# A change to a kernel

A Trainium2 kernel in raw Bass. Each change is traced through the code before it is run; then its result is given, and at the end why.

## The inputs

The reference program's inputs, by name, type and shape:

~~~text
L0_attn_x: float32 [2, 1024, 512]
L0_attn_w_qkv: float32 [512, 768]
L0_attn_w_o: float32 [512, 512]
L0_ffn_W_up: float32 [512, 512]
L0_ffn_gate_w: float32 [4, 512]
L0_ffn_expert_bias: float32 [4]
L0_ffn_lora_A: float32 [4, 8, 512]
L0_ffn_lora_B: float32 [4, 512, 8]
L1_attn_Wq: float32 [512, 512]
L1_attn_Wk: float32 [128, 512]
L1_attn_Wv: float32 [128, 512]
L1_attn_Wo: float32 [512, 512]
L1_ffn_gate_q: int32 [1792, 512]
L1_ffn_gate_absmax: float32 [14336]
L1_ffn_up_q: int32 [1792, 512]
L1_ffn_up_absmax: float32 [14336]
L1_ffn_down_q: int32 [512, 1792]
L1_ffn_down_absmax: float32 [14336]
~~~

## The kernel

This version passes the check below. Parts that the changes do not touch are left out, as marked.

~~~python
from contextlib import ExitStack
import concourse.bass as bass
from concourse import mybir
F32 = mybir.dt.float32
BF16 = mybir.dt.bfloat16
I32 = mybir.dt.int32
ALU = mybir.AluOpType
ACT = mybir.ActivationFunctionType
AX = mybir.AxisListType
P = 128
T = 2048
D = 512
KC = D // P
NT = T // P
SEQ = 1024
NB = SEQ // P
H, KV, HD = 32, 8, 16
HALF = HD // 2
QK = (H + KV) * HD
QKV = QK + KV * HD
RB = QK // P
NE, NR = 4, 8
M = 1792
MC = M // P
TOP = 128
WINDOW = 8
WAVES = 32
NEG = -1.0e30
TAKEN = -3.0e38
NTILE = 2 * NB
SCOL = [P * j * (j + 1) // 2 for j in range(NB + 1)]
TB = 4
TW = T // TB
DQ = M // 4
CREDIT = 64
ONE_DMA = 16
POOL_JOINS = 4
def kernel_program(nc, poly, x, wqkv0, wo0, wup, gate_lora, expert_bias, lora_b, wqkv1, wo1,
                   gate_q, gate_am, up_q, up_am, down_q, down_am,
                   rope_cos, rope_sin, ident, causal, quantile, kappa, out):
    qkT = [nc.dram_tensor(f"qkT_{l}", [3, 2, QK, SEQ], BF16, kind="Internal").ap() for l in (0, 1)]
    v_d = [nc.dram_tensor(f"v_rows_{l}", [2, SEQ, KV * HD], F32, kind="Internal").ap() for l in (0, 1)]
    o_d = [nc.dram_tensor(f"attended_{l}", [WAVES, SEQ, 2 * HD], F32, kind="Internal").ap() for l in (0, 1)]
    xT_d = nc.dram_tensor("xT_rows", [P, KC, T], F32, kind="Internal").ap()
    w_d = nc.dram_tensor("gate_up_weights", [2, KC, P, M], F32, kind="Internal").ap()
    wd_d = nc.dram_tensor("down_weights", [MC, P, D], F32, kind="Internal").ap()
    ctx = ExitStack()
    with ctx:
        sems = {}
        def sem(name):
            if name not in sems:
                sems[name] = ctx.enter_context(nc.semaphore(name))
            return sems[name]
        def sb(c, name, shape, dt=F32):
            return c.enter_context(nc.sbuf_tensor(name, shape, dt))
        resid = sb(ctx, "resid", [P, NT, D])
        identf = sb(ctx, "identf", [P, P])
        identb = sb(ctx, "identb", [P, P], BF16)
        fold = sb(ctx, "fold", [P, HD])
        causalf = sb(ctx, "causalf", [P, P])
        causalb = sb(ctx, "causalb", [P, P], BF16)
        banks = ctx.enter_context(nc.psum_tensor("banks", [P, 8, 512], F32))
        def stand_alone(eng):
            eng.wait_ge(sem("started"), 1)
        def credit_dma(eng, *names):
            for n in names:
                eng.sem_inc(sem(n), ONE_DMA)
        def credit(eng, l, *names):
            for n in names:
                eng.sem_inc(sem(f"{n}_{l}"), CREDIT)
        def barrier(eng, n):
            own = "pool_phase_ended" if eng is nc.gpsimd else "phase_ended"
            eng.drain().then_inc(sem(own), 1)
            eng.wait_ge(sem("phase_ended"), 4 * n)
            if n >= POOL_JOINS:
                eng.wait_ge(sem("pool_phase_ended"), n - POOL_JOINS + 1)
        def token_tile(i):
            return resid[:, bass.ds(i, 1), :].rearrange("p a n -> p (a n)")
        def over_tiles(eng, body):
            for seq in range(2):
                with eng.Fori(0, NB // 2 - seq) as t:
                    for k in range(2):
                        body(t * 2 + (k + seq * NB), t * 2 + k, seq, k, False)
            for k in range(2):
                body(NT - 2 + k, NB - 2 + k, 1, k, k == 1)
        def over_waves(eng, wave):
            with eng.Fori(0, WAVES // 2 - 1) as t:
                for k in range(2):
                    wave(t * 2 + k, k, 2)
            wave(WAVES - 2, 0, 1)
            wave(WAVES - 1, 1, 0)
        def project_buffers(c, l):
            b = {}
# ... lines 94 to 125 left out
        QKV_PS = banks[:, 0:2, :].rearrange("p a n -> p (a n)")
        UP_PS = banks[:, 2, :]
        TX_PS = banks[:, 3, :].rearrange("p (c n) -> p c n", c=KC)
        TR_PS = banks[:, 4:6, :].rearrange("p a n -> p (a n)")[:, 0:QK].rearrange("p (c n) -> p c n", c=RB)
        GL_PS = banks[:, 6, 0:NE + NE * NR]
        ZT_PS = banks[0:NE * NR, 7, 0:P]
        N_WEIGHTS = [9, 3]
        N_STORES = [4, 5]
        def slot_stores(l, i, k):
            return (i - k) * 8 * N_STORES[l]
        def project_sync(eng, l, b, wqkv):
            def s(n):
                return sem(f"{n}_{l}")
# ... lines 139 to 142 left out
            if l == 0:
                for k in range(2):
                    eng.dma_start(b["xin", k][:, :], x[k * P:(k + 1) * P, :]).then_inc(s(f"x_in{k}"), 16)
                loads += [(identf[:, :], ident), (causalf[:, :], causal),
                          (b["wup"][:, :, :], wup.rearrange("(c p) n -> p c n", p=P)),
                          (b["gl"][:, :, :], gate_lora.rearrange("(c p) n -> p c n", p=P)),
                          (b["lb"][:, :], lora_b),
                          (b["bias"][:, :], expert_bias.to_broadcast([P, NE]))]
            for dst, src in loads:
                eng.dma_start(dst, src).then_inc(s("weights_in"), 16)
            def body(i, pos, seq, k, last):
                eng.wait_ge(sem(f"parts_ready_{l}"), CREDIT + i + 1)
                stand_alone(eng)
                for part in range(3):
                    dst = qkT[l][part, seq].rearrange("(c p) t -> p c t", p=P)
                    eng.dma_start(dst[:, :, bass.ts(pos, P)], b["parts", k][:, part]).then_inc(s(f"stored{k}"), 16)
                if l == 1:
                    eng.wait_ge(sem(f"xT_ready_{l}"), CREDIT + i + 1)
                    stand_alone(eng)
                eng.wait_ge(sem(f"qkv_free_{l}"), CREDIT + i + 1)
                stand_alone(eng)
                eng.dma_start(v_d[l][seq][bass.ts(pos, P), :], b["v", k][:, :]).then_inc(s(f"stored{k}"), 16)
                if l == 1:
                    eng.dma_start(xT_d[:, :, bass.ts(i, P)], b["xT", k][:, :, :]).then_inc(s(f"stored{k}"), 16)
                elif not (isinstance(i, int)):
                    eng.wait_ge(sem("x_used_0"), CREDIT + i + 1)
                    stand_alone(eng)
                    eng.dma_start(b["xin", k][:, :], x[bass.ts(i + 2, P), :]).then_inc(s(f"x_in{k}"), 16)
            over_tiles(eng, body)
            for k in range(2):
                eng.wait_ge(sem(f"stored{k}_{l}"), ONE_DMA + slot_stores(l, NT + k, k))
        def project_tensor(pe, l, b):
            def transpose_x(i, k):
                pe.wait_ge(sem(f"xn_ready_{l}"), CREDIT + i + 1)
                for c in range(KC):
                    mm = nc.tensor.transpose(TX_PS[:, c, :], b["xn", k][:, c * P:(c + 1) * P], identf[:, :])
                mm.then_inc(sem(f"x_transposed_{l}"), 1)
            credit(pe, l, "x_transposed", "qkv_done", "gl_done", "r_transposed", "z_transposed", "up_done")
            pe.wait_ge(sem(f"weights_in_{l}"), 16 * N_WEIGHTS[l])
            transpose_x(0, 0)
            def body(i, pos, seq, k, last):
                pe.wait_ge(sem(f"xT_ready_{l}"), CREDIT + i + 1)
                pe.wait_ge(sem(f"qkv_free_{l}"), CREDIT + i)
# ... lines 186 to 213 left out
        def project_scalar(act, l, b):
            def head(i, k):
                act.wait_ge(sem(f"var_ready_{l}"), CREDIT + i + 1)
                nc.scalar.activation(b["sd", k][:, :], b["mv", k][:, 1:2], ACT.Sqrt,
                                     bias=b["eps"][:, :]).then_inc(sem(f"sd_ready_{l}"), 1)
            def copy_x(i, k):
                act.wait_ge(sem(f"x_transposed_{l}"), CREDIT + i + 1)
                nc.scalar.activation(b["xT", k][:, :, :], TX_PS, ACT.Copy).then_inc(sem(f"xT_ready_{l}"), 1)
# ... lines 222 to 224 left out
            copy_x(0, 0)
            def body(i, pos, seq, k, last):
                if not last:
                    head(i + 1, 1 - k)
# ... lines 229 to 239 left out
        def project_vector(v, l, b):
# ... lines 241 to 272 left out
            norm(0, 0)
            def body(i, pos, seq, k, last):
                if not last:
                    norm(i + 1, 1 - k)
                v.wait_ge(sem(f"qkv_done_{l}"), CREDIT + i + 1)
# ... lines 278 to 281 left out
                x1, x2 = hv[:, :, 0, :], hv[:, :, 1, :]
                cos = b["cos"][:, bass.ds(pos, 1), :].to_broadcast([P, H + KV, HALF])
                sin = b["sin"][:, bass.ds(pos, 1), :].to_broadcast([P, H + KV, HALF])
                for n, (src, tab) in enumerate(((x1, cos), (x2, sin), (x1, sin), (x2, cos))):
                    dve.tensor_tensor(b["t", n][:, :, :], src, tab, ALU.mult)
# ... lines 287 to 294 left out
                if l == 0:
# ... lines 296 to 309 left out
                    dve.tensor_tensor(b["zm", k][:, :].rearrange("p (e r) -> p e r", e=NE),
                                      GL_PS[:, NE:].rearrange("p (e r) -> p e r", e=NE),
                                      b["oh"][:, :].rearrange("p (e a) -> p e a", a=1).to_broadcast([P, NE, NR]),
                                      ALU.mult).then_inc(sem("zm_ready_0"), 1)
                v.wait_ge(sem(f"part1_ready_{l}"), CREDIT + i + 1)
# ... lines 315 to 324 left out
            over_tiles(v, body)
        def dequantise(eng, e, q, am, res, sign, mag, acc):
            def op(*a):
                e.tensor_scalar(*a)
                eng.drain()
            def op2(*a):
                e.tensor_tensor(*a)
                eng.drain()
            op(mag, q, 1.0, -7.5, ALU.mult, ALU.add)
            op(sign, mag, 2.0, 1.0, ALU.mult, ALU.mult)
            op(sign, sign, 1.0, -1.0, ALU.min, ALU.max)
            op2(mag, mag, sign, ALU.mult)
            op(mag, mag, 1.0, -4.0, ALU.mult, ALU.add)
            for y, co in ((acc, poly[0]), (res, poly[1])):
                op(y, mag, co[0], co[1], ALU.mult, ALU.add)
                for c in co[2:]:
                    op2(y, y, mag, ALU.mult)
                    op(y, y, 1.0, c, ALU.mult, ALU.add)
            op2(acc, acc, sign, ALU.mult)
            op2(res, res, acc, ALU.add)
            op2(res, res, am, ALU.mult)
        def dequantise_gate_up(pool, b):
            nc.gpsimd.memset(b["token"][:, :], 0.0)
            pool.drain()
            for m, (q_d, am_d) in enumerate(((gate_q, gate_am), (up_q, up_am))):
                with pool.Fori(0, KC) as c:
                    for u in range(4):
                        k, n = u % 2, (c + m * KC) * 2 + u // 2
                        cols = slice(u * DQ, (u + 1) * DQ)
                        pool.dma_start(b["q", k][:, :], q_d[bass.ts(c, P), cols]).then_inc(sem(f"dq_moved{k}"), 16)
                        for h in range(2):
                            pool.dma_start(b["am", k][64 * h:64 * h + 64, :],
                                           am_d[bass.ds(c * 2 + h, 1), cols].to_broadcast([64, DQ])
                                           ).then_inc(sem(f"dq_moved{k}"), 16)
                        pool.wait_ge(sem(f"dq_moved{k}"), n * 64 + 48)
                        nc.gpsimd.tensor_tensor(b["token"][:, :], b["token"][:, :], b["token"][:, :], ALU.mult)
                        dequantise(pool, nc.gpsimd, b["q", k][:, :], b["am", k][:, :], b["res", k][:, :],
                                   b["sign"][:, :], b["mag"][:, :], b["acc"][:, :])
                        pool.dma_start(w_d[m][bass.ds(c, 1), :, cols].rearrange("a p n -> (a p) n"),
                                       b["res", k][:, :]).then_inc(sem(f"dq_moved{k}"), 16)
            for k in range(2):
                pool.wait_ge(sem(f"dq_moved{k}"), 64 * 4 * KC)
        def attend_buffers(c, l):
            b = {}
            for k in range(2):
                b["K", k] = sb(c, f"K{l}{k}", [P, SEQ], BF16)
                b["Q", k] = sb(c, f"Q{l}{k}", [P, 2, SEQ], BF16)
                b["V", k] = sb(c, f"V{l}{k}", [P, NB, 32])
                b["O", k] = sb(c, f"O{l}{k}", [P, NB, 2 * HD])
                b["OT", k] = sb(c, f"OT{l}{k}", [P, 4, P])
                b["sum", k] = sb(c, f"sum{l}{k}", [P, 2, NB])
                b["rsum", k] = sb(c, f"rsum{l}{k}", [P, 2, NB])
                b["PT", k] = sb(c, f"PT{l}{k}", [P, NB, P])
                b["nmax", k] = sb(c, f"nmax{l}{k}", [P, 2, NB])
                b["P", k] = sb(c, f"P{l}{k}", [P, SEQ])
            b["zeroV"] = sb(c, f"zeroV{l}", [P, 32])
            if l == 1:
                for k in range(2):
                    b["S", k] = sb(c, f"S{k}", [P, 2, SCOL[NB]])
                    for n in STATE:
                        b[n, k] = sb(c, f"{n}{k}", [P, 2, NB])
                    b["junk", k] = sb(c, f"junk{k}", [P, SEQ], BF16)
                for n in [f"{e}{n}" for e in "pv" for n in range(1, 9)] + ["theta", "half", "minus", "cols"]:
                    b[n] = sb(c, n, [P, 2, NB])
                for k in range(3):
                    b["Y", k] = sb(c, f"Y{k}", [P, SEQ])
                b["E"] = sb(c, "E", [P, SCOL[NB]])
                b["top8"] = sb(c, "top8", [P, 2, NB, 8])
                b["pick"] = sb(c, "pick", [P, 2, NB, 8])
                b["iota8"] = sb(c, "iota8", [P, 8])
                b["dw_q"] = sb(c, "dw_q", [P, D // 2], I32)
                for n in ("am", "res", "sign", "mag", "acc"):
                    b[f"dw_{n}"] = sb(c, f"dw_{n}", [P, D // 2])
                b["token"] = sb(c, "token", [P, 1])
                b["after"] = sb(c, "after", [P, 2, NB, 8])
                b["settled"] = sb(c, "settled", [P, 2, NB])
                b["open"] = sb(c, "open", [P, 32])
                b["openT"] = sb(c, "openT", [P, 32])
                b["row"] = sb(c, "row", [P, 1])
                b["any"] = sb(c, "any", [1, 1], I32)
                b["quant"] = sb(c, "quant", [P, NB])
                b["kappa"] = sb(c, "kappa", [P, NB])
            return b
        STATE = ("max", "ssq", "t", "nt", "cnt", "lo", "clo", "hi", "chi", "kap", "blo", "bhi")
        def width(j):
            return P * (j + 1)
        ACT_PASSES = 4 * 2 * (NB - 1) + NB - 1
        def s_ps(n):
            return banks[:, 2 * (n % 2):2 * (n % 2) + 2, :].rearrange("p a n -> p (a n)")
        def pt_ps(m):
            return banks[:, 4 + m % 2, :].rearrange("p (c q) -> p c q", c=4)
        OT_PS = banks[:, 6, :].rearrange("p (a q) -> p a q", a=4)
        OQ_PS = banks[:, 7, 0:4 * HD].rearrange("p (a d) -> p a d", a=4)
        HALVES = [1 if j < 4 else 2 for j in range(NB)]
        PT_AT = [sum((HALVES * 2)[:n]) for n in range(NTILE + 1)]
        PT_WAVE = PT_AT[NTILE]
        def attend_sync(eng, l, b):
            def s(n):
                return sem(f"{n}_{l}")
            credit_dma(eng, f"o_out0_{l}", f"o_out1_{l}")
            if l == 1:
                eng.dma_start(b["quant"][:, :], quantile).then_inc(sem("tables_in"), 16)
                eng.dma_start(b["kappa"][:, :], kappa).then_inc(sem("tables_in"), 16)
            with eng.Fori(0, 2) as q:
                with eng.Fori(0, KV) as g:
                    for k in range(2):
                        w = (q * KV + g) * 2 + k
                        eng.wait_ge(sem(f"s_done_{l}"), CREDIT + (w - 1) * NTILE)
                        stand_alone(eng)
                        for part in range(3):
                            rows = qkT[l][part][bass.ds(q, 1)].rearrange("a r t -> (a r) t")
                            kr = rows[bass.ds(g * HD + H * HD, HD), :]
                            qr = rows[bass.ds(g * 4 * HD + k * 2 * HD, 2 * HD), :].rearrange("(h d) t -> d h t", d=HD)
                            for rep in range(3 if part < 2 else 2):
                                at = (3 * part + rep) * HD
# ... lines 440 to 443 left out
                        stand_alone(eng)
                        vr = v_d[l][bass.ds(q, 1)].rearrange("a (c p) d -> (a p) c d", p=P)
                        eng.dma_start(b["V", k][:, :, 0:HD], vr[:, :, bass.ds(g * HD, HD)]).then_inc(s(f"v_in{k}"), 16)
            for k in range(2):
                eng.wait_ge(sem(f"o_out{k}_{l}"), ONE_DMA + 16 * WAVES // 2)
        def attend_tensor(pe, l, b):
            def scores(n, k, w):
                r, j = divmod(n, NB)
                if n == 0:
                    pe.wait_ge(sem(f"qk_in{k}_{l}"), (w - k + 2) * 128)
                ps = s_ps(n)
                pe.wait_ge(sem(("p_ready_0", "s_stored_1")[l]), CREDIT + w * NTILE + (n - 1))
                for lo in range(0, width(j), 512):
                    hi = min(lo + 512, width(j))
                    nc.tensor.matmul(ps[:, lo:hi], b["Q", k][:, r, j * P:(j + 1) * P], b["K", k][:, lo:hi],
                                     start=True, stop=(hi != width(j)))
                nc.tensor.matmul(ps[:, j * P:(j + 1) * P], identb[:, :], causalb[:, :],
                                 start=False, stop=True).then_inc(sem(f"s_done_{l}"), 1)
            def turn(n, k, w):
                pe.wait_ge(sem(f"p_ready_{l}"), CREDIT + w * NTILE + (n + 1))
                j = n % NB
                for h in range(HALVES[j]):
                    m = PT_AT[n] + h
                    pe.wait_ge(sem(f"pt_used{m % 2}_{l}"), CREDIT + w * (PT_WAVE // 2) + m // 2)
                    for c in range(min(4, j + 1 - 4 * h)):
                        at = (4 * h + c) * P
                        mm = nc.tensor.transpose(pt_ps(m)[:, c, :], b["P", n % 2][:, at:at + P], identf[:, :])
                    mm.then_inc(sem(f"turned_{l}"), 1)
# ... lines 472 to 487 left out
            def rows(m, w):
                pe.wait_ge(sem(f"ot_copied_{l}"), CREDIT + w * 4 + (m + 1))
                pe.wait_ge(sem(f"oq_read_{l}"), CREDIT + w * 4 + m)
                for a in range(4):
                    mm = nc.tensor.matmul(OQ_PS[:, a, :], b["OT", m % 2][:, a, :], fold[:, :], start=True, stop=True)
                mm.then_inc(sem(f"rows_done_{l}"), 1)
            def wave(w, k, left):
                if l == 1 and left == 2:
                    for n in range(2):
                        scores(n, k, w + 2)
                for n in range(NTILE):
                    if l == 0 and n + 2 < NTILE:
                        scores(n + 2, k, w)
                    elif l == 0 and left:
                        scores(n + 2 - NTILE, 1 - k, w + 1)
                    turn(n, k, w)
                    if n > 0:
                        values(n - 1, k, w)
                    if n % 4 == 1 and n > 1:
                        rows(n // 4 - 1, w)
                    if l == 1 and left == 2 and 0 < n < NTILE - 1:
                        scores(n + 1, k, w + 2)
                values(NTILE - 1, k, w)
                rows(3, w)
# ... lines 512 to 521 left out
        def pt_copy(eng, copy, l, b, n, w, h):
            m = PT_AT[n] + h
            blocks = min(4, n % NB + 1 - 4 * h)
            eng.wait_ge(sem(f"turned_{l}"), CREDIT + w * PT_WAVE + (m + 1))
            eng.wait_ge(sem(f"value_done_{l}"), CREDIT + w * NTILE + (n - 1))
            copy(b["PT", n % 2][:, 4 * h:4 * h + blocks, :], pt_ps(m)[:, 0:blocks, :]).then_inc(
                sem(f"pt_used{m % 2}_{l}"), 1)
        def attend_scalar(act, l, b):
            def copy(dst, src):
                return nc.scalar.activation(dst, src, ACT.Copy)
            def ot_copy(m, w):
                act.wait_ge(sem(f"value_done_{l}"), CREDIT + w * NTILE + (4 * m + 4))
                act.wait_ge(sem(f"rows_done_{l}"), CREDIT + w * 4 + (m - 1))
                copy(b["OT", m % 2][:, :, :], OT_PS).then_inc(sem(f"ot_copied_{l}"), 1)
            def store(k, w):
                act.wait_ge(sem(f"o_ready_{l}"), CREDIT + w * 4 + 4)
                act.dma_start(o_d[l][bass.ds(w, 1)].rearrange("a (c p) d -> (a p) c d", p=P),
                              b["O", k][:, :, :]).then_inc(sem(f"o_out{k}_{l}"), 16)
            def exp0(n, k, w):
                r, j = divmod(n, NB)
                act.wait_ge(sem("max_ready_0"), CREDIT + w * NTILE + (n + 1))
                before = PT_AT[n - 1] if n >= 2 else PT_AT[n + NTILE - 1] - PT_WAVE
                act.wait_ge(sem("turned_0"), CREDIT + w * PT_WAVE + before)
                nc.scalar.activation(b["P", n % 2][:, 0:width(j)], s_ps(n)[:, 0:width(j)], ACT.Exp,
                                     bias=b["nmax", k][:, r, j:j + 1],
                                     accum_out=b["sum", k][:, r, j:j + 1]).then_inc(sem("p_ready_0"), 1)
            def wave0(w, k, left):
                for n in range(NTILE):
                    if n + 1 < NTILE:
                        exp0(n + 1, k, w)
                    elif left:
                        exp0(0, 1 - k, w + 1)
                    if HALVES[n % NB] == 2:
                        pt_copy(act, copy, l, b, n, w, 1)
                    if n % 4 == 0 and n > 0:
                        ot_copy(n // 4 - 1, w)
                ot_copy(3, w)
                store(k, w)
            NJ = NB - 1
            PASS = 2 * NJ
            def square(n, k, w):
                r, j = divmod(n, NB)
                if j:
                    act.wait_ge(sem("s_stored_1"), CREDIT + w * NTILE + (n + 1))
                    one(k, w, 0, r, j, ACT.Square, j * P, "ssq", None)
            def one(k, w, p, r, j, func, cols, result, bias):
                n = p * PASS + r * NJ + j - 1
                act.wait_ge(sem("act_pass_1"), CREDIT + w * ACT_PASSES + (n - 1))
                x = SCOL[j]
                more = {"bias": bias} if bias is not None else {}
                nc.scalar.activation(b["junk", (n + k) % 2][:, 0:cols], b["S", k][:, r, x:x + cols], func,
                                     accum_out=b[result, k][:, r, j:j + 1], **more).then_inc(sem("act_pass_1"), 1)
            def signs(k, w, rnd):
                for r in range(2):
                    act.wait_ge(sem("t_ready_1"), CREDIT + (w * 3 + rnd) * 2 + (r + 1))
                    for j in range(1, NB):
                        one(k, w, rnd + 1, r, j, ACT.Sign, width(j), "cnt", b["nt", k][:, r, j:j + 1])
            def signs4(n, k, w):
                if 0 < n < NB:
                    if n == 1:
                        act.wait_ge(sem("t4_ready_1"), CREDIT + w * 2 + 1)
                    one(k, w, 4, 0, n, ACT.Sign, width(n), "cnt", b["nt", k][:, 0, n:n + 1])
            def exp1(n, k, w):
                r, j = divmod(n, NB)
                act.wait_ge(sem("max_ready_1"), CREDIT + w + 1)
                act.wait_ge(sem("p_ready_1"), CREDIT + w * NTILE + (n - NB + 1))
                x = SCOL[j]
                nc.scalar.activation(b["E"][:, x:x + width(j)], b["S", k][:, r, x:x + width(j)], ACT.Exp,
                                     bias=b["nmax", k][:, r, j:j + 1]).then_inc(sem("e_ready_1"), 1)
# ... lines 591 to 635 left out
        def bracket(eng, e, b, tmp, k, rs, signed):
            target = TOP - 3.5
            up, down, dlo, dclo, dhi, dchi, move, step = (b[f"{tmp}{n}"][:, rs, 1:NB] for n in range(1, 9))
            c = {n: b[n, k][:, rs, 1:NB] for n in STATE}
            ts, tt = e.tensor_scalar, e.tensor_tensor
            cnt = b["cnt", k][:, signed, 1:NB]
            tt(cnt, cnt, b["cols"][:, signed, 1:NB], ALU.add)
            eng.drain()
            tt(cnt, cnt, b["half"][:, signed, 1:NB], ALU.mult)
            eng.drain()
            ts(up, c["cnt"], TOP + 0.25, None, ALU.is_gt)
            ts(down, c["cnt"], TOP - WINDOW + 0.75, None, ALU.is_lt)
            ts(step, c["cnt"], 1.0, -target, ALU.mult, ALU.add)
            ends = ((dlo, c["t"], c["lo"], up), (dclo, c["cnt"], c["clo"], up),
                    (dhi, c["t"], c["hi"], down), (dchi, c["cnt"], c["chi"], down))
            for d, new, old, _ in ends:
                tt(d, new, old, ALU.subtract)
# ... lines 653 to 656 left out
            tt(c["blo"], c["blo"], up, ALU.add)
            tt(c["bhi"], c["bhi"], down, ALU.add)
            tt(move, up, down, ALU.add)
            eng.drain()
            for d, _, old, _ in ends:
# ... lines 662 to 665 left out
            tt(span, c["hi"], c["lo"], ALU.subtract)
            tt(counts, c["clo"], c["chi"], ALU.subtract)
            tt(off, c["lo"], c["t"], ALU.subtract)
            ts(ahead, c["clo"], 1.0, -target, ALU.mult, ALU.add)
            eng.drain()
            ts(both, both, 1.0, 1.0, ALU.min, ALU.mult)
            tt(span, span, ahead, ALU.mult)
            ts(counts, counts, 1.0, 1.0, ALU.max, ALU.mult)
            tt(off, off, step, ALU.subtract)
            eng.drain()
            if eng is nc.gpsimd:
                tt(counts, counts, b["minus"][:, rs, 1:NB], ALU.pow)
            else:
                e.reciprocal(counts, counts)
            eng.drain()
            tt(span, span, counts, ALU.mult)
            eng.drain()
            tt(span, span, off, ALU.add)
            eng.drain()
            tt(span, span, both, ALU.mult)
            eng.drain()
            tt(step, step, span, ALU.add)
            eng.drain()
            tt(step, step, move, ALU.mult)
            eng.drain()
            tt(c["t"], c["t"], step, ALU.add)
            eng.drain()
            if eng is nc.gpsimd:
                ts(c["nt"], c["t"], -1.0, None, ALU.mult)
                eng.drain()
        def attend_gpsimd(pool, b):
            g = nc.gpsimd
            PASS = 2 * (NB - 1)
            credit(pool, 1, "t_ready", "t4_ready")
            g.memset(b["token"][:, :], 0.0)
            g.memset(b["half"][:, :, :], 0.5)
            g.memset(b["minus"][:, :, :], -1.0)
            for j in range(1, NB):
                g.memset(b["cols"][:, :, j:j + 1], float(width(j)))
            pool.drain()
            pool.wait_ge(sem("att_consts_1"), 1)
            pool.wait_ge(sem("tables_in"), 32)
            def load_down(c, k):
                cols = slice(k * D // 2, (k + 1) * D // 2)
                pool.dma_start(b["dw_q"][:, :], down_q[bass.ts(c, P), cols]).then_inc(sem("dw_moved"), 16)
                for h in range(2):
                    pool.dma_start(b["dw_am"][64 * h:64 * h + 64, :],
                                   down_am[bass.ds(c * 2 + h, 1), cols].to_broadcast([64, D // 2])
                                   ).then_inc(sem("dw_moved"), 16)
            def down(c, k):
                w = c * 2 + k
                pool.wait_ge(sem("dw_moved"), w * 64 + 48)
                g.tensor_tensor(b["token"][:, :], b["token"][:, :], b["token"][:, :], ALU.mult)
                dequantise(pool, g, *(b[f"dw_{n}"][:, :] for n in ("q", "am", "res", "sign", "mag", "acc")))
                pool.dma_start(wd_d[bass.ds(c, 1), :, k * D // 2:(k + 1) * D // 2].rearrange("a p n -> (a p) n"),
                               b["dw_res"][:, :]).then_inc(sem("dw_moved"), 16)
            def wave(w, k):
                for r in range(2):
                    rs = slice(r, r + 1)
                    pool.wait_ge(sem("act_pass_1"), CREDIT + w * ACT_PASSES + (r + 1) * (NB - 1))
                    stand_alone(pool)
                    u1 = b["p1"][:, rs, 1:NB]
                    g.tensor_tensor(u1, b["ssq", k][:, rs, 1:NB], b["half"][:, rs, 1:NB], ALU.pow)
                    for n in ("blo", "bhi", "lo", "hi", "clo", "chi"):
                        g.memset(b[n, k][:, rs, 1:NB], 0.0)
                    pool.drain()
                    for name, tab in (("t", "quant"), ("kap", "kappa")):
                        g.tensor_tensor(b[name, k][:, rs, 1:NB], u1,
                                        b[tab][:, 1:NB].rearrange("p (a n) -> p a n", a=1), ALU.mult)
                    pool.drain()
                    g.tensor_scalar(b["nt", k][:, rs, 1:NB], b["t", k][:, rs, 1:NB], -1.0, None, ALU.mult)
                    pool.drain()
                    pool.sem_inc(sem("t_ready_1"), 1)
                for rnd in range(3):
                    for r in range(2):
                        pool.wait_ge(sem("act_pass_1"), CREDIT + w * ACT_PASSES + (rnd + 1) * PASS + (r + 1) * (NB - 1))
                        stand_alone(pool)
                        bracket(pool, g, b, "p", k, slice(r, r + 1), slice(r, r + 1))
                        if rnd < 2:
                            pool.sem_inc(sem("t_ready_1"), 1)
                        else:
                            pool.sem_inc(sem("t4_ready_1"), 1)
            with pool.Fori(0, MC) as t:
                for k in range(2):
                    load_down(t, k)
                    wave(t * 2 + k, k)
                    down(t, k)
            with pool.Fori(MC, WAVES // 2) as t:
                for k in range(2):
                    wave(t * 2 + k, k)
            pool.wait_ge(sem("dw_moved"), 64 * 2 * MC)
        def attend_vector(v, l, b):
            dve = nc.vector
            def out_rows(m, k, w):
                r, j0 = (4 * m) // NB, (4 * m) % NB
                v.wait_ge(sem(f"rows_done_{l}"), CREDIT + w * 4 + (m + 1))
                if l == 0:
                    v.wait_ge(sem("p_ready_0"), CREDIT + w * NTILE + (4 * m + 4))
                dve.reciprocal(b["rsum", k][:, r, j0:j0 + 4], b["sum", k][:, r, j0:j0 + 4])
                v.drain()
                if m == 0:
                    v.wait_ge(sem(f"o_out{k}_{l}"), ONE_DMA + (w - k) * 8)
                dve.tensor_tensor(b["O", k][:, j0:j0 + 4, r * HD:(r + 1) * HD], OQ_PS,
                                  b["rsum", k][:, r, j0:j0 + 4].rearrange("p (a o) -> p a o", o=1).to_broadcast([P, 4, HD]),
                                  ALU.mult)
                v.drain().then_inc(sem(f"oq_read_{l}"), 1)
                v.sem_inc(sem(f"o_ready_{l}"), 1)
            for k in range(2):
                dve.memset(b["V", k][:, :, HD:32], 0.0)
            dve.memset(b["zeroV"][:, :], 0.0)
            if l == 0:
                credit(v, l, "max_ready", "oq_read", "o_ready", "pt_used0")
                v.drain().then_inc(sem("att_consts_0"), 1)
                def maxes(n, k, w):
                    r, j = divmod(n, NB)
                    v.wait_ge(sem("s_done_0"), CREDIT + w * NTILE + (n + 1))
                    dve.tensor_reduce(b["nmax", k][:, r, j:j + 1], s_ps(n)[:, 0:width(j)], AX.X, ALU.max,
                                      negate=True).then_inc(sem("max_ready_0"), 1)
                def wave0(w, k, left):
                    for n in range(NTILE):
                        if n + 2 < NTILE:
                            maxes(n + 2, k, w)
                        elif left:
                            maxes(n + 2 - NTILE, 1 - k, w + 1)
                        pt_copy(v, dve.tensor_copy, l, b, n, w, 0)
                        if n % 4 == 1 and n > 1:
                            out_rows(n // 4 - 1, k, w)
                    out_rows(3, k, w)
# ... lines 794 to 803 left out
            def store_scores(n, k, w):
                r, j = divmod(n, NB)
                x = SCOL[j]
                v.wait_ge(sem("s_done_1"), CREDIT + w * NTILE + (n + 1))
                dve.tensor_scalar(b["S", k][:, r, x:x + width(j)], s_ps(n)[:, 0:width(j)], 1.0, None, ALU.mult,
                                  ALU.max, accum_out=b["max", k][:, r, j:j + 1]).then_inc(sem("s_stored_1"), 1)
            def end_store(k):
                v.drain()
                dve.tensor_scalar(b["nmax", k][:, :, :], b["max", k][:, :, :], -1.0, None, ALU.mult)
                v.drain().then_inc(sem("max_ready_1"), 1)
# ... lines 814 to 832 left out
            def choose(k):
# ... lines 834 to 836 left out
                def each(ap):
                    return ap.rearrange("p (a n) -> p a n", n=1).to_broadcast([P, NB - 1, 8])
                dve.tensor_scalar(u1, c["cnt"], -1.0, TOP - 1.0, ALU.mult, ALU.add)
                dve.tensor_scalar(u2, c["cnt"], float(TOP), None, ALU.is_equal)
# ... lines 841 to 843 left out
                for r in range(2):
                    dve.tensor_tensor(pick[:, r, 1:NB, :],
                                      b["iota8"][:, :].rearrange("p (a n) -> p a n", a=1).to_broadcast([P, NB - 1, 8]),
                                      each(b["v1"][:, r, 1:NB]), ALU.is_equal)
                dve.tensor_tensor(u2, u2, c["t"], ALU.mult)
# ... lines 849 to 883 left out
            def select(k, w):
                left_open = v.value_load(b["any"][:, :], min_val=0, max_val=1)
                with v.If(left_open > 0):
                    v.wait_ge(sem("e_ready_1"), CREDIT + w * NTILE + NB)
                    for r in range(2):
# ... lines 889 to 903 left out
            def count4(k, w):
                v.wait_ge(sem("t4_ready_1"), CREDIT + w * 2 + 2)
                for j in range(1, NB):
                    if j % 3 == 1 and j > 1:
                        v.drain()
                    dve.tensor_scalar(b["Y", j % 3][:, 0:width(j)], b["S", k][:, 1, SCOL[j]:SCOL[j] + width(j)],
                                      b["t", k][:, 1, j:j + 1], None, ALU.is_ge, ALU.add,
                                      accum_out=b["cnt", k][:, 1, j:j + 1])
                v.drain()
                v.wait_ge(sem("act_pass_1"), CREDIT + (w + 1) * ACT_PASSES)
                bracket(v, dve, b, "v", k, slice(0, 2), slice(0, 1))
# ... lines 915 to 921 left out
                    dve.scalar_tensor_tensor(b["P", n % 2][:, 0:width(j)], b["S", k][:, r, x:x + width(j)],
                                             b["theta"][:, r, j:j + 1], b["E"][:, x:x + width(j)],
                                             ALU.is_ge, ALU.mult,
                                             accum_out=b["sum", k][:, r, j:j + 1]).then_inc(sem("p_ready_1"), 1)
# ... lines 926 to 933 left out
            def wave1(w, k, left):
                count4(k, w)
                window(k, w)
                choose(k)
                select(k, w)
                products(k, w, left)
                out_rows(3, k, w)
                if left == 2:
                    end_store(k)
# ... lines 943 to 947 left out
        def output_buffers(c, l):
            b = {}
            for k in range(2):
                b["o", k] = sb(c, f"o{l}{k}", [P, D])
                b["oT", k] = sb(c, f"oT{l}{k}", [P, KC, P])
                b["res", k] = sb(c, f"res{l}{k}", [P, D])
            b["wo"] = sb(c, f"wo{l}", [P, KC, D])
            return b
        def ot_bank(k):
            return banks[:, k, :].rearrange("p (c n) -> p c n", c=KC)
        def output_sync(eng, l, b, wo):
# ... lines 959 to 961 left out
            def load(pos, seq, k):
                src = o_d[l][seq * (WAVES // 2):(seq + 1) * (WAVES // 2), bass.ts(pos, P), :]
                eng.dma_start(b["o", k][:, :].rearrange("p (w d) -> p w d", d=2 * HD),
                              src.rearrange("w p d -> p w d")).then_inc(sem(f"o_in{k}_{l}"), 16)
            def store(i, k):
                if l == 1:
                    eng.wait_ge(sem("y_added_1"), CREDIT + i + 1)
                    stand_alone(eng)
                    eng.dma_start(out[bass.ts(i, P), :], b["res", k][:, :]).then_inc(sem(f"out{k}"), 16)
            for k in range(2):
                load(k, 0, k)
            for seq in range(2):
                with eng.Fori(0, NB // 2 - 1) as t:
                    for k in range(2):
                        i = t * 2 + (k + seq * NB)
# ... lines 977 to 989 left out
        def output_tensor(pe, l, b):
            def turn(i, k):
                pe.wait_ge(sem(f"o_in{k}_{l}"), (i - k) * 8 + 16)
                pe.wait_ge(sem(f"oT_ready_{l}"), CREDIT + i - 1)
                for c in range(KC):
                    mm = nc.tensor.transpose(ot_bank(k)[:, c, :], b["o", k][:, c * P:(c + 1) * P], identf[:, :])
                mm.then_inc(sem(f"o_turned_{l}"), 1)
            credit(pe, l, "o_turned", "y_done")
            pe.wait_ge(sem(f"wo_in_{l}"), 16)
            turn(0, 0)
            def body(i, pos, seq, k, last):
                if not last:
                    turn(i + 1, 1 - k)
                pe.wait_ge(sem(f"oT_ready_{l}"), CREDIT + i + 1)
                pe.wait_ge(sem(f"y_added_{l}"), CREDIT + i - 1)
                for c in range(KC):
                    mm = nc.tensor.matmul(banks[:, 2 + k, :], b["oT", k][:, c, :], b["wo"][:, c, :],
                                          start=(c == 0), stop=(c == KC - 1))
                mm.then_inc(sem(f"y_done_{l}"), 1)
            over_tiles(pe, body)
        def output_scalar(act, l, b):
            credit(act, l, "oT_ready")
            def body(i, pos, seq, k, last):
                act.wait_ge(sem(f"o_turned_{l}"), CREDIT + i + 1)
                act.wait_ge(sem(f"y_done_{l}"), CREDIT + i - 1)
                nc.scalar.activation(b["oT", k][:, :, :], ot_bank(k), ACT.Copy).then_inc(sem(f"oT_ready_{l}"), 1)
            over_tiles(act, body)
        def output_vector(v, l, b):
            credit(v, l, "y_added")
            def body(i, pos, seq, k, last):
                v.wait_ge(sem(f"y_done_{l}"), CREDIT + i + 1)
                if l == 1:
                    v.wait_ge(sem(f"out{k}"), ONE_DMA + (i - k) * 8)
                dst = b["res", k][:, :] if l else token_tile(i)
                nc.vector.tensor_tensor(dst, banks[:, 2 + k, :], token_tile(i), ALU.add)
                v.drain().then_inc(sem(f"y_added_{l}"), 1)
            over_tiles(v, body)
        def ffn_buffers(c):
            b = {}
            b["w"] = sb(c, "w_gu", [P, 2, KC, M])
            b["wd"] = sb(c, "w_down", [P, MC, D])
            b["h"] = sb(c, "h", [P, MC, TW])
            for k in range(2):
                b["x", k] = sb(c, f"ffn_x{k}", [P, KC, TW])
                b["sil", k] = sb(c, f"sil{k}", [P, TW])
            return b
        def ffn_sync(eng, b):
            def load_x(k, tb):
                eng.dma_start(b["x", k][:, :, :], xT_d[:, :, tb * TW:(tb + 1) * TW]).then_inc(sem(f"ffx_in{k}"), 16)
            load_x(0, 0)
            for n in range(MC // 2):
                cols = slice(n * 2 * P, (n + 1) * 2 * P)
                for u in range(2):
                    eng.dma_start(b["w"][:, u, :, cols],
                                  w_d[u].rearrange("c p n -> p c n")[:, :, cols]).then_inc(sem(f"w_in{n}"), 16)
            load_x(1, 1)
            eng.dma_start(b["wd"][:, :, :], wd_d.rearrange("c p n -> p c n")).then_inc(sem("wd_in"), 16)
            for k in range(2):
                eng.wait_ge(sem("gu_done_f"), CREDIT + (k + 1) * MC)
                stand_alone(eng)
                load_x(k, k + 2)
        def ffn_tensor(pe, b):
            credit(pe, "f", "gu_done", "down_done")
            with pe.Fori(0, TB // 2) as t:
                for k in range(2):
                    tb = t * 2 + k
                    pe.wait_ge(sem(f"ffx_in{k}"), t * 16 + 16)
                    for m in range(MC):
                        pe.wait_ge(sem(f"w_in{m // 2}"), 16 * 2)
                        pe.wait_ge(sem("h_ready_f"), CREDIT + tb * MC + (m - 1))
                        for u in range(2):
                            for c in range(KC):
# ... lines 1062 to 1064 left out
                    pe.wait_ge(sem("wd_in"), 16)
                    pe.wait_ge(sem("h_ready_f"), CREDIT + (tb + 1) * MC)
                    for a in range(TW // P):
                        pe.wait_ge(sem("down_added_f"), CREDIT + tb * (TW // P) + (a - 3))
                        for m in range(MC):
                            mm = nc.tensor.matmul(banks[:, 4 + a, :], b["h"][:, m, a * P:(a + 1) * P], b["wd"][:, m, :],
                                                  start=(m == 0), stop=(m == MC - 1))
                        mm.then_inc(sem("down_done_f"), 1)
        def ffn_scalar(act, b):
            credit(act, "f", "sil_ready")
            with act.Fori(0, TB) as tb:
                for m in range(MC):
                    act.wait_ge(sem("gu_done_f"), CREDIT + tb * MC + (m + 1))
                    act.wait_ge(sem("h_ready_f"), CREDIT + tb * MC + (m - 1))
                    nc.scalar.activation(b["sil", m % 2][:, :], banks[:, m % 2, :], ACT.Silu).then_inc(sem("sil_ready_f"), 1)
        def ffn_vector(v, b):
            dve = nc.vector
            credit(v, "f", "h_ready", "down_added")
            with v.Fori(0, TB) as tb:
                for m in range(MC):
                    v.wait_ge(sem("sil_ready_f"), CREDIT + tb * MC + (m + 1))
                    v.wait_ge(sem("down_done_f"), CREDIT + tb * (TW // P))
                    dve.tensor_tensor(b["h"][:, m, :], banks[:, 2 + m % 2, :], b["sil", m % 2][:, :],
                                      ALU.mult).then_inc(sem("h_ready_f"), 1)
                for a in range(TW // P):
                    i = tb * (TW // P) + a
                    v.wait_ge(sem("down_done_f"), CREDIT + i + 1)
                    dve.tensor_tensor(token_tile(i), banks[:, 4 + a, :], token_tile(i), ALU.add).then_inc(
                        sem("down_added_f"), 1)
        layers = [(wqkv0, wo0), (wqkv1, wo1)]
        dq_ctx = ExitStack()
        dq = {}
        for k in range(2):
            dq["q", k] = sb(dq_ctx, f"dq_q{k}", [P, DQ], I32)
            dq["am", k] = sb(dq_ctx, f"dq_am{k}", [P, DQ])
            dq["res", k] = sb(dq_ctx, f"dq_res{k}", [P, DQ])
        for n in ("sign", "mag", "acc"):
            dq[n] = sb(dq_ctx, f"dq_{n}", [P, DQ])
        dq["token"] = sb(dq_ctx, "dq_token", [P, 1])
        bufs = {}
        for l in (0, 1):
            for name, make in (("project", project_buffers), ("attend", attend_buffers)):
                with ExitStack() as c:
                    bufs[name, l] = make(c, l)
            if l == 1:
                with ExitStack() as c:
                    bufs["ffn"] = ffn_buffers(c)
            with ExitStack() as c:
                bufs["output", l] = output_buffers(c, l)
            if l == 0:
                dq_ctx.close()
        block = ctx.enter_context(nc.Block())
        @block.sync
        def _(sp):
            sp.sem_inc(sem("started"), 1)
            for l, (wqkv, wo) in enumerate(layers):
                project_sync(sp, l, bufs["project", l], wqkv)
                barrier(sp, 4 * l + 1)
                attend_sync(sp, l, bufs["attend", l])
                barrier(sp, 4 * l + 2)
                if l == 1:
                    ffn_sync(sp, bufs["ffn"])
                barrier(sp, 4 * l + 3)
                output_sync(sp, l, bufs["output", l], wo)
                barrier(sp, 4 * l + 4)
        @block.tensor
        def _(pe):
            for l in (0, 1):
                project_tensor(pe, l, bufs["project", l])
                barrier(pe, 4 * l + 1)
                attend_tensor(pe, l, bufs["attend", l])
                barrier(pe, 4 * l + 2)
                if l == 1:
                    ffn_tensor(pe, bufs["ffn"])
                barrier(pe, 4 * l + 3)
                output_tensor(pe, l, bufs["output", l])
                barrier(pe, 4 * l + 4)
        @block.scalar
        def _(act):
            for l in (0, 1):
                project_scalar(act, l, bufs["project", l])
                barrier(act, 4 * l + 1)
                attend_scalar(act, l, bufs["attend", l])
                barrier(act, 4 * l + 2)
                if l == 1:
                    ffn_scalar(act, bufs["ffn"])
                barrier(act, 4 * l + 3)
                output_scalar(act, l, bufs["output", l])
                barrier(act, 4 * l + 4)
        @block.vector
        def _(v):
            for l in (0, 1):
                project_vector(v, l, bufs["project", l])
                barrier(v, 4 * l + 1)
                attend_vector(v, l, bufs["attend", l])
                barrier(v, 4 * l + 2)
                if l == 1:
                    ffn_vector(v, bufs["ffn"])
                barrier(v, 4 * l + 3)
                output_vector(v, l, bufs["output", l])
                barrier(v, 4 * l + 4)
        @block.gpsimd
        def _(pool):
            dequantise_gate_up(pool, dq)
            for n in range(POOL_JOINS, 6):
                barrier(pool, n)
            attend_gpsimd(pool, bufs["attend", 1])
            for n in range(6, 9):
                barrier(pool, n)
NF4 = [-1.0, -0.6961928009986877, -0.5250730514526367, -0.39491748809814453, -0.28444138169288635,
       -0.18477343022823334, -0.09105003625154495, 0.0, 0.07958029955625534, 0.16093020141124725,
       0.24611230194568634, 0.33791524171829224, 0.44070982933044434, 0.5626170039176941,
       0.7229568362236023, 1.0]
def shape_constants():
    import numpy as np
    from math import erf, exp, pi
    inv = (np.float32(1.0) / np.float32(10000.0) ** (np.arange(0, HD, 2, dtype=np.float32) / np.float32(HD))).astype(np.float32)
    angle = np.arange(SEQ, dtype=np.float32)[:, None] * inv[None, :]
    cos, sin = (np.float32(0.5) * f(angle).astype(np.float32) for f in (np.cos, np.sin))
    def normal_quantile(q):
        lo, hi = -10.0, 10.0
        for _ in range(60):
            mid = (lo + hi) / 2
            if 0.5 + 0.5 * erf(mid / 2 ** 0.5) < q:
                lo = mid
            else:
                hi = mid
        return lo
    quantile, kappa = np.zeros((P, NB), np.float32), np.zeros((P, NB), np.float32)
    for j in range(1, NB):
        for p in range(P):
            length = j * P + p + 1
            z = -normal_quantile((TOP - 4.0) / length)
            quantile[p, j] = z / (j * P) ** 0.5
            kappa[p, j] = (2 * pi) ** 0.5 * exp(z * z / 2) / length / (j * P) ** 0.5
    code = np.array(NF4)
    above, below = code[8:], -code[7::-1]
# ... lines 1202 to 1208 left out
def lay_out(a):
    import numpy as np
    c = np.ascontiguousarray
    return {
# ... lines 1213 to 1221 left out
        "up_q": c(a["L1_ffn_up_q"].T), "up_am": c(a["L1_ffn_up_absmax"].reshape(M, D // 64).T),
        "down_q": c(a["L1_ffn_down_q"].T), "down_am": c(a["L1_ffn_down_absmax"].reshape(D, M // 64).T),
    }
def kernel(**inputs):
    import numpy as np
    import concourse.bacc as bacc
    from concourse.bass_utils import run_bass_kernel_spmd
    constants, poly = shape_constants()
    arrays = {**lay_out({k: np.asarray(v) for k, v in inputs.items()}), **constants}
    nc = bacc.Bacc("TRN2", target_bir_lowering=False, num_devices=1)
    args = {n: nc.dram_tensor(f"in_{n}", a.shape, mybir.dt.from_np(a.dtype), kind="ExternalInput").ap()
            for n, a in arrays.items()}
    out = nc.dram_tensor("out_y", (T, D), F32, kind="ExternalOutput").ap()
# ... lines 1235 to 1238 left out
~~~

## The check

Each version is built for the chip and then run in the instruction-level simulator with its race detector on. The run must end, and the outputs must be finite and agree with the reference within bounds. A version can fail by a data race, a semaphore race, a deadlock, NaN or inf, wrong values, a read of memory that it has not written, or a refusal by the build. The simulator fills memory that was never written with NaN and refuses most reads of bytes that still belong to an earlier tile.

## Change 1, to the kernel above

~~~diff
--- before.py
+++ after.py
@@ -34,6 +34,7 @@
 DQ = M // 4
 CREDIT = 64
 ONE_DMA = 16
+DOWN_EARLY = 7
 POOL_JOINS = 4
 def kernel_program(nc, poly, x, wqkv0, wo0, wup, gate_lora, expert_bias, lora_b, wqkv1, wo1,
                    gate_q, gate_am, up_q, up_am, down_q, down_am,
@@ -392,10 +393,6 @@
                 b["top8"] = sb(c, "top8", [P, 2, NB, 8])
                 b["pick"] = sb(c, "pick", [P, 2, NB, 8])
                 b["iota8"] = sb(c, "iota8", [P, 8])
-                b["dw_q"] = sb(c, "dw_q", [P, D // 2], I32)
-                for n in ("am", "res", "sign", "mag", "acc"):
-                    b[f"dw_{n}"] = sb(c, f"dw_{n}", [P, D // 2])
-                b["token"] = sb(c, "token", [P, 1])
                 b["after"] = sb(c, "after", [P, 2, NB, 8])
                 b["settled"] = sb(c, "settled", [P, 2, NB])
                 b["open"] = sb(c, "open", [P, 32])
@@ -693,11 +690,28 @@
             if eng is nc.gpsimd:
                 ts(c["nt"], c["t"], -1.0, None, ALU.mult)
                 eng.drain()
-        def attend_gpsimd(pool, b):
+        def load_down(pool, b, c, k):
+            cols = slice(k * D // 2, (k + 1) * D // 2)
+            pool.dma_start(b["q"][:, :], down_q[bass.ts(c, P), cols]).then_inc(sem("dw_moved"), 16)
+            for h in range(2):
+                pool.dma_start(b["am"][64 * h:64 * h + 64, :],
+                               down_am[bass.ds(c * 2 + h, 1), cols].to_broadcast([64, D // 2])
+                               ).then_inc(sem("dw_moved"), 16)
+        def dequantise_down(pool, b, c, k):
+            pool.wait_ge(sem("dw_moved"), (c * 2 + k) * 64 + 48)
+            nc.gpsimd.tensor_tensor(b["token"][:, :], b["token"][:, :], b["token"][:, :], ALU.mult)
+            dequantise(pool, nc.gpsimd, *(b[n][:, :] for n in ("q", "am", "res", "sign", "mag", "acc")))
+            pool.dma_start(wd_d[bass.ds(c, 1), :, k * D // 2:(k + 1) * D // 2].rearrange("a p n -> (a p) n"),
+                           b["res"][:, :]).then_inc(sem("dw_moved"), 16)
+        def down_chunks(pool, b, first, last):
+            with pool.Fori(first, last) as c:
+                for k in range(2):
+                    load_down(pool, b, c, k)
+                    dequantise_down(pool, b, c, k)
+        def attend_gpsimd(pool, b, dw):
             g = nc.gpsimd
             PASS = 2 * (NB - 1)
             credit(pool, 1, "t_ready", "t4_ready")
-            g.memset(b["token"][:, :], 0.0)
             g.memset(b["half"][:, :, :], 0.5)
             g.memset(b["minus"][:, :, :], -1.0)
             for j in range(1, NB):
@@ -705,20 +719,6 @@
             pool.drain()
             pool.wait_ge(sem("att_consts_1"), 1)
             pool.wait_ge(sem("tables_in"), 32)
-            def load_down(c, k):
-                cols = slice(k * D // 2, (k + 1) * D // 2)
-                pool.dma_start(b["dw_q"][:, :], down_q[bass.ts(c, P), cols]).then_inc(sem("dw_moved"), 16)
-                for h in range(2):
-                    pool.dma_start(b["dw_am"][64 * h:64 * h + 64, :],
-                                   down_am[bass.ds(c * 2 + h, 1), cols].to_broadcast([64, D // 2])
-                                   ).then_inc(sem("dw_moved"), 16)
-            def down(c, k):
-                w = c * 2 + k
-                pool.wait_ge(sem("dw_moved"), w * 64 + 48)
-                g.tensor_tensor(b["token"][:, :], b["token"][:, :], b["token"][:, :], ALU.mult)
-                dequantise(pool, g, *(b[f"dw_{n}"][:, :] for n in ("q", "am", "res", "sign", "mag", "acc")))
-                pool.dma_start(wd_d[bass.ds(c, 1), :, k * D // 2:(k + 1) * D // 2].rearrange("a p n -> (a p) n"),
-                               b["dw_res"][:, :]).then_inc(sem("dw_moved"), 16)
             def wave(w, k):
                 for r in range(2):
                     rs = slice(r, r + 1)
@@ -745,12 +745,12 @@
                             pool.sem_inc(sem("t_ready_1"), 1)
                         else:
                             pool.sem_inc(sem("t4_ready_1"), 1)
-            with pool.Fori(0, MC) as t:
+            with pool.Fori(0, MC - DOWN_EARLY) as t:
                 for k in range(2):
-                    load_down(t, k)
+                    load_down(pool, dw, t + DOWN_EARLY, k)
                     wave(t * 2 + k, k)
-                    down(t, k)
-            with pool.Fori(MC, WAVES // 2) as t:
+                    dequantise_down(pool, dw, t + DOWN_EARLY, k)
+            with pool.Fori(MC - DOWN_EARLY, WAVES // 2) as t:
                 for k in range(2):
                     wave(t * 2 + k, k)
             pool.wait_ge(sem("dw_moved"), 64 * 2 * MC)
@@ -1092,6 +1092,9 @@
                     dve.tensor_tensor(token_tile(i), banks[:, 4 + a, :], token_tile(i), ALU.add).then_inc(
                         sem("down_added_f"), 1)
         layers = [(wqkv0, wo0), (wqkv1, wo1)]
+        dw = {"q": sb(ctx, "dw_q", [P, D // 2], I32), "token": sb(ctx, "dw_token", [P, 1])}
+        for n in ("am", "res", "sign", "mag", "acc"):
+            dw[n] = sb(ctx, f"dw_{n}", [P, D // 2])
         dq_ctx = ExitStack()
         dq = {}
         for k in range(2):
@@ -1166,9 +1169,12 @@
         @block.gpsimd
         def _(pool):
             dequantise_gate_up(pool, dq)
-            for n in range(POOL_JOINS, 6):
-                barrier(pool, n)
-            attend_gpsimd(pool, bufs["attend", 1])
+            nc.gpsimd.memset(dw["token"][:, :], 0.0)
+            down_chunks(pool, dw, 0, 3)
+            barrier(pool, POOL_JOINS)
+            down_chunks(pool, dw, 3, DOWN_EARLY)
+            barrier(pool, POOL_JOINS + 1)
+            attend_gpsimd(pool, bufs["attend", 1], dw)
             for n in range(6, 9):
                 barrier(pool, n)
 NF4 = [-1.0, -0.6961928009986877, -0.5250730514526367, -0.39491748809814453, -0.28444138169288635,
~~~

### Trace

1. Hunks in order.
 - `DOWN_EARLY = 7` is a new constant.
 - `attend_buffers` loses `dw_q`, the five `dw_*` float tiles and `token`.
 - `load_down`, `dequantise_down` and `down_chunks` move out of `attend_gpsimd` and take a buffer dict. They use `dw_moved`, `down_q`, `down_am` and `wd_d`.
 - `attend_gpsimd` gains the argument `dw` and loses `g.memset(b["token"][:, :], 0.0)`.
 - Its loops become `Fori(0, MC - DOWN_EARLY)` and `Fori(MC - DOWN_EARLY, WAVES // 2)`.
 - Seven `dw` tiles are allocated in `ctx`.
 - The Pool block adds a token memset, `down_chunks(0, 3)` before barrier 4 and `down_chunks(3, 7)` before barrier 5.

2. Space and lifetime. Does the new permanent allocation overlap anything?
 - Six tiles of 256 four-byte elements are 6 KiB per partition, plus the token.
 - Layer 1 attention lost the same amount.
 - The feed-forward phase is 57344 + 28672 + 28672 + 16384 + 4096 = 135168 bytes. With `resid` at 32768 and the small constants it comes to about 170 KB before the 6 KiB. The Trainium skill's SBUF page gives about 208 KiB usable, so this phase is clear of the limit.
 - The project total cannot be formed, since `project_buffers` is left out.
 - `dw` is entered in `ctx` before `dq_ctx` and is not closed by `dq_ctx.close()`. Layer 1 buffers may reuse `dq` bytes but not `dw` bytes.
 - `dequantise_gate_up` ends with `pool.wait_ge(sem(f"dq_moved{k}"), 64 * 4 * KC)`, before Pool's first barrier increment, so the `dq` release is still protected.

3. Chunk coverage.
 - The first call does c = 0, 1, 2 and the second does c = 3 to 6.
 - The attention loop has t = 0 to 6, with c = t + 7 = 7 to 13. All 14 chunks are written once, each with k = 0 and 1.
 - Waves: t = 0 to 6 gives waves 0 to 13, and t = 7 to 15 gives waves 14 to 31. All 32 are present.
 - `t_ready` and `t4_ready` therefore receive the same counts as before.

4. Semaphore `dw_moved`. Can a wait be met by the wrong DMAs?
 - Each half issues three loads and one store, 64 in all.
 - At c = 0, k = 0 the wait is 48, with 48 issued. At c = 0, k = 1 it is 64 + 48 = 112, with 112 issued, so the first store must also have landed.
 - At c = 6, k = 1 it is 13*64 + 48 = 880. At c = 7, k = 0 it is 14*64 + 48 = 944, with exactly 896 + 48 issued.
 - The last half, c = 13, k = 1, waits for 27*64 + 48 = 1776. The final wait is 64*2*14 = 1792.
 - Every wait equals everything issued, so a later transfer cannot fill in for an earlier one. No semaphore race arises here.

5. Reuse of `q`, `am` and `res`.
 - The next load overwrites `q` and `am` after the previous `dequantise`, whose closing `op2(res, res, am, ALU.mult)` is followed by `eng.drain()`. Their reads are finished.
 - `res` may still be read by the previous store when the next loads are issued. It is written only after the wait that includes that store.
 - Across barrier 4 the last store of c = 2 is covered too. Its source `dw["res"]` is permanent, and c = 3, k = 0 waits for 6*64 + 48 = 432, which includes it. The same holds across barrier 5.

6. Barriers. Could Pool's extra work lock the others?
 - Pool reaches barrier 4, increments `pool_phase_ended` to 1, then waits for `phase_ended` 16.
 - The other four engines wait for 16 and Pool 1 at n = 4, then 20 and Pool 2 at n = 5.
 - `down_chunks` waits only for its own DMAs. Others can wait longer, but no cycle forms.
 - `wd_d` is read in `ffn_sync`, after barrier 6. Pool reaches that barrier only past `pool.wait_ge(sem("dw_moved"), 64 * 2 * MC)`.

7. The token. Who writes it before the first read, and is that write finished?
 - The new lines are `nc.gpsimd.memset(dw["token"][:, :], 0.0)` followed directly by `down_chunks(pool, dw, 0, 3)`.
 - The first Pool compute instruction after the memset is `nc.gpsimd.tensor_tensor(b["token"][:, :], b["token"][:, :], b["token"][:, :], ALU.mult)` at c = 0, k = 0. It reads and rewrites the same `[P, 1]` tile.
 - Between them stand three `dma_start` calls on `dw_q` and `dw_am`, and the wait for 48. None touches the token, and no increment hangs on the memset.
 - The old memset in `attend_gpsimd` was followed by `half`, `minus` and `cols` memsets and then `pool.drain()`. The move left that drain behind. `dequantise_gate_up` has its own token memset directly followed by `pool.drain()`.

8. Does the DMA wait supply the missing order?
 - Those DMAs move other bytes. Their completion says their data has landed, not that the memset has.
 - The Trainium skill's PSUM page distinguishes dispatch from completion: the sequencer waits for earlier engine instructions to be dispatched, and a drain is the standalone completion point. The wait alone does not therefore follow completion of the memset.
 - Could program order suffice on Pool? The GPSIMD page says each core finishes its share of N before starting N+1, with the hazard between different cores. The token's partitions coincide in both instructions, so each core reads what it wrote itself. On silicon the value would likely be right.
 - The race detector, however, needs an ordering edge, and this pair carries neither a semaphore nor a drain. The printed dependent Pool pairs, such as those inside `dequantise`, are separated by `eng.drain()`. That shows the form of order the kernel supplies, though it does not prove what the detector demands.
 - This stays an open same-engine read-after-write and write-after-write pair.

9. Later token accesses. After the first `tensor_tensor`, `dequantise` drains many times before the next token access, in `down_chunks` and in the attention loop alike. Only the first pair is exposed.

10. The remaining `attend_gpsimd` setup. `half`, `minus` and `cols` are still written before `pool.drain()`. Expressions such as `bass.ds(c * 2 + h, 1)` with c = t + 7 reach at most 27 of 28 rows of `down_am`. Operand shapes and dtypes are as before.

11. Weighing. Counts, coverage, lifetimes and barriers close. One fault candidate remains: the token memset and the first token multiply on Pool, with no drain between them. It occurs on every schedule, early in the run, and would be met before any output exists. The values would be zero either way, so wrong numbers are unlikely. The forecast is a data-race report on `dw_token`, with the doubt that in-order work on the same Pool cores may be accepted as order.

Verdict before the run: it fails with a data race (chance of passing: 36 in 100).

### Result

The version failed with a data race.

~~~text
RaceCondition: Single-core race (core 0)
READ(dw_token) without proper synchronization with prior op WRITE(dw_token) which is Pool instruction #1258, but this READ is only synchronized with Pool instructions through #1256.
Prior Instruction I-12785 :  PL Memset wait:S[dq_moved1]>=1024 out=[dt.float32@dw_token_set:[[1, 128], [1, 1]]] mode=Const constant=0 
Current Instruction I-12817 :  PL TensorTensor wait:S[dw_moved]>=R[Pool_tmp_12814] out=[dt.float32@dw_token_set:[[1, 128], [1, 1]]] in=[dt.float32@dw_token_set:[[1, 128], [1, 1]], dt.float32@dw_token_set:[[1, 128], [1, 1]]] op=AluOpType.mult 
Prior Instruction Traceback:
  File
~~~

## Trying a fix

Step 7 found this. The WRITE, Pool #1258, is the new `dw_token` memset; the READ is the first token multiply, synchronized only through #1256. A repair must complete the memset first: a `pool.drain()` directly after it serves both `down_chunks` calls. The traceback is cut.

~~~diff
--- before.py
+++ after.py
@@ -1171,4 +1171,5 @@
             dequantise_gate_up(pool, dq)
             nc.gpsimd.memset(dw["token"][:, :], 0.0)
+            pool.drain()
             down_chunks(pool, dw, 0, 3)
             barrier(pool, POOL_JOINS)
~~~

The drain stands between the memset and the first multiply, in the form that `dequantise_gate_up` already uses for its own token. It adds no semaphore count and no space. Later token accesses follow the drains in `dequantise`. What remains is a second fault that the early stop hid, such as one over the `dw` tiles or the left-out project buffers; the counts in steps 3, 4 and 6 speak against it. Chance of passing: 90 in 100.

The patched version passed the check.

The run confirms the cause and shows no second fault behind it; the patched version was not run on a chip. The patch cures the fault for the check: the drain puts a completion point between memset and multiply. It gives up no part of the change. By the printed code and the pages, the result on a chip does not depend on the drain. The forecast's doubt over the left-out project buffers did not come true.

## Why change 1 failed

The deciding rule comes from the message: the detector does not take issue order on Pool as order, so the read needs a drain or a semaphore after the write. Before the change, `pool.drain()` stood between each token memset and its first multiply.

On the printed lines the token is read only by its own multiply and feeds no result.

On a chip. Only the checker objects to this; by the code and the pages no harm to the result on a chip follows (not run).

The trace in hindsight. Step 7 decided it. Step 8 left open whether the detector takes Pool program order as order; the message settles that it does not.

Step 11 is false in "The values would be zero either way": a read ahead of the memset takes the old bytes. The right reason for harmless outputs is that no printed line uses the token elsewhere. Step 1 is also wrong that `down_chunks` moved out of `attend_gpsimd`: it is new, and `dequantise_down` is the old `down` renamed.

The recounted waits in steps 4 and 5, the chunk coverage in step 3 and the barrier counts in step 6 hold. Step 2 could not form the project total from the printed lines; the patched version shows that the build accepts the space.

To carry over. When a memset is moved out of a setup block, check that a drain, or a wait that covers the memset, still stands between it and its first reader on the same engine. A wait on DMAs to other tiles that Pool issued with no drain or covering wait after the memset does not order the memset before the next Pool instruction that reads it.
